# A change to a kernel

A Trainium2 kernel in Tile. Each change is traced through the code before it is run; then its result is given, and at the end why.

## The inputs

The reference program's inputs, by name, type and shape:

~~~text
L0_attn_x: float32 [2, 2048, 256]
L0_attn_Wq: float32 [256, 256]
L0_attn_bq: float32 [256]
L0_attn_Wk: float32 [256, 256]
L0_attn_bk: float32 [256]
L0_attn_Wv: float32 [256, 256]
L0_attn_bv: float32 [256]
L0_attn_Wo: float32 [256, 256]
L0_attn_bo: float32 [256]
L0_ffn_wqkv: float32 [2, 256, 1536]
L0_ffn_q_scale: float32 [2, 64]
L0_ffn_k_scale: float32 [2, 64]
L0_ffn_wo: float32 [2, 512, 256]
L0_ffn_ln_g: float32 [2, 256]
L0_ffn_ln_b: float32 [2, 256]
L0_ffn_w1: float32 [2, 256, 1364]
L0_ffn_b1: float32 [2, 1364]
L0_ffn_w2: float32 [2, 682, 256]
L0_ffn_b2: float32 [2, 256]
~~~

## The kernel

This version passes the check below. Parts that the changes do not touch are left out, as marked.

~~~python
# ... lines 1 to 3 stand in the diff
import concourse.bass as bass
import concourse.tile as tile
from concourse import mybir
from concourse.masks import make_identity
from concourse._compat import with_exitstack
F32 = mybir.dt.float32
F32R = mybir.dt.float32r
BF16 = mybir.dt.bfloat16
AF = mybir.ActivationFunctionType
ALU = mybir.AluOpType
AX = mybir.AxisListType
PSUM = bass.MemoryType.PSUM
DRAM = bass.MemoryType.DRAM
P = 128
B, N, C = 2, 2048, 256
NT = N // P
NBLK = N // 512
EPS = 1e-5
H1, D1 = 16, 16
NG = 4
SL = 32
DEPTH = 2
H2, D2 = 8, 64
INNER = H2 * D2
WINDOW = 128
HID = int(C * 4 * 2 / 3)
NHC = (HID + P - 1) // P
HCS = [min(P, HID - k * P) for k in range(NHC)]
MASKED = -1.0e30
W1COLS = 2 * (HID // P) * P + 64 + HCS[-1]
W1CHUNKS = (W1COLS + P - 1) // P
@with_exitstack
def tile_sandwich(
    ctx: ExitStack,
    tc: tile.TileContext,
# ... lines 39 to 45 left out
    wqkv2: bass.AP,
    qks: bass.AP,
    wo2: bass.AP,
# ... lines 49 to 52 left out
    w2: bass.AP,
# ... lines 54 to 57 left out
):
    nc = tc.nc
    xb = x.rearrange("b (k t p) c -> b k p t c", t=4, p=P)
    ob = out.rearrange("b (k t p) c -> b k p t c", t=4, p=P)
    const = ctx.enter_context(tc.tile_pool(name="const", bufs=1))
    small = ctx.enter_context(tc.tile_pool(name="small", bufs=4))
    ident = const.tile([P, P], F32, name="ident")
    make_identity(nc, ident)
    mhalf = const.tile([P, 16], F32, name="mhalf")
    nc.gpsimd.memset(mhalf, -0.5)
    dram = ctx.enter_context(tc.tile_pool(name="dram", bufs=1, space=DRAM))
    res_d = {
        (b, k): dram.tile([P, 4, C], F32, name=f"res_{b}_{k}") for b in range(B) for k in range(NBLK)
    }
    rotary_d = [
        [dram.tile([P, 2, P], F32, name=f"rotary_{l}_{i}") for i in range(NT)] for l in range(DEPTH)
    ]
    def rsqrt(dst, src, n):
        nc.gpsimd.tensor_tensor(dst, src, mhalf[:, :n], ALU.pow)
    def ln_stats(views):
        n = len(views)
        mv = small.tile([P, n, 2], F32, tag="mv", name="mv")
        for t, parts in enumerate(views):
            st = small.tile([P, len(parts), 6], F32, tag="st", name="st")
            for i, v in enumerate(parts):
                nc.vector.bn_stats(st[:, i, :], v)
            nc.vector.bn_aggr(mv[:, t, :], st.rearrange("p a b -> p (a b)"))
        rstd = small.tile([P, n], F32, tag="rstd", name="rstd")
        nc.gpsimd.tensor_scalar(rstd, mv[:, :, 1], EPS, None, ALU.add)
        rsqrt(rstd, rstd, n)
        return [(mv[:, t, 0:1], rstd[:, t : t + 1]) for t in range(n)]
    def ln_apply(dst, src, stat):
        nc.vector.tensor_scalar(dst, src, stat[0], stat[1], ALU.subtract, ALU.mult)
    def products(out, lh, ll, rh, rl, first, last):
        nc.tensor.matmul(out, lh, rh, start=first, stop=False)
        nc.tensor.matmul(out, lh, rl, start=False, stop=False)
        nc.tensor.matmul(out, ll, rh, start=False, stop=last)
    with ExitStack() as sa:
        c1 = sa.enter_context(tc.tile_pool(name="c1", bufs=1))
# ... lines 97 to 99 left out
        ppv = sa.enter_context(tc.tile_pool(name="ppv", bufs=1, space=PSUM))
        def mx(name):
            return pmx.tile([P, 1024], F32, tag="mx", name=name)
        def one(name, dtype=F32):
            return psc.tile([P, 512 if dtype == F32 else 1024], dtype, tag="sc", name=name)
        x00 = w.tile([P, 4, C], F32, tag="xt", name="xt")
        nc.sync.dma_start(x00, xb[0, 0])
        def split_weights(name, src, nk, n):
            hi = c1.tile([P, nk, n], F32R, name=f"{name}h")
            lo = c1.tile([P, nk, n], F32R, name=f"{name}l")
            sv = src.rearrange("(k p) o -> p k o", p=P)
            for o in range(0, n, 256):
                raw = w.tile([P, nk, 256], F32, tag="raw", name="raw", bufs=1)
# ... lines 113 to 123 left out
        woh, wol = split_weights("wo1", wo1, 2, C)
# ... lines 125 to 142 left out
        def project(b, k):
            if (b, k) == (0, 0):
                xt = x00
            else:
                xt = w.tile([P, 4, C], F32, tag="xt", name="xt")
# ... lines 148 to 150 left out
            stats = ln_stats([[xt[:, t, :]] for t in range(4)])
# ... lines 152 to 157 left out
            for c in range(2):
                tp = one("tp")
# ... lines 160 to 166 left out
            for t in range(4):
                pv = one("pv0")[:, :C]
# ... lines 169 to 216 left out
                    parts = w.tile([P, 3, 512], BF16, tag="parts", name="parts", bufs=3)
# ... lines 218 to 233 left out
        def load_keys(b, g, i, blocks=range(NBLK)):
# ... lines 235 to 247 left out
        def row_max():
            for u, (b, g, k) in enumerate(units):
                q, keys = qs[u], ks[(4 * b + g) % 2]
                pm = w.tile([P, 4, 4, 2], F32, tag="pm", name="pm")
                for t in range(4):
                    for j in range(4):
                        for half in range(2):
                            sc = mx("sm")
# ... lines 256 to 268 left out
        def finish_max(u, pm):
            nm = small.tile([P, 16], F32, tag="nm", name="nm")
# ... lines 271 to 291 left out
        def attend():
            def values(u, s, pe, pv):
                b, g, k = units[u]
                for j in range(4):
                    h = 4 * g + j
                    nc.tensor.matmul(
                        pv[SL * j : SL * (j + 1), :],
                        va[b, s][:, 17 * h : 17 * h + SL],
                        pe[:, j, :],
                        start=(s == 0),
                        stop=(s == NT - 1),
                    )
                if s == NT - 1:
                    collect(u, pv)
            waiting = None
            for u, (b, g, k) in enumerate(units):
                q, keys = qs[u], ks[(4 * b + g) % 2]
                pv = ppv.tile([P, 512], F32, tag="pv", name="pv")
                for s in range(NT):
                    pe = w.tile([P, 4, 512], F32, tag="pe", name="pe", bufs=2)
                    for j in range(4):
                        sc = one("se")
# ... lines 314 to 318 left out
                    if waiting is not None:
                        values(*waiting)
                    waiting = (u, s, pe, pv)
                    if (u, s) == (len(units) - 1, NT - 1):
                        values(*waiting)
# ... lines 324 to 335 left out
        def close_block(b, k):
            xt = w.tile([P, 4, C], F32, tag="xt", name="xt")
            nc.sync.dma_start(xt, xb[b, k])
            rs = small.tile([P, 64], F32, tag="rs1", name="rs1", bufs=2)
# ... lines 340 to 350 left out
            rb = w.tile([P, 2, 512], F32, tag="rb1", name="rb1", bufs=1)
            nc.sync.dma_start(rb, rd.rearrange("c p t -> p c t"))
            oh = w.tile([P, 2, 512], F32R, tag="xh", name="oh", bufs=1)
            ol = w.tile([P, 2, 512], F32R, tag="xl", name="ol", bufs=1)
# ... lines 355 to 362 left out
            for t in range(4):
                py = one("py")[:, :C]
                for c in range(2):
                    products(
# ... lines 367 to 370 left out
                        wol[:, c, :],
# ... lines 372 to 374 left out
                nc.vector.tensor_tensor(y[:, t, :], py, bo, ALU.add)
                yield
            stats = ln_stats([[y[:, t, :]] for t in range(4)])
            for t in range(4):
                ln_apply(y[:, t, :], y[:, t, :], stats[t])
                yield
            nc.gpsimd.tensor_tensor(y, y, xt, ALU.add)
            nc.sync.dma_start(res_d[b, k], y)
        LEAD = 20
        for k in range(NBLK):
            for _ in project(0, k):
                pass
# ... lines 387 to 392 left out
        for _ in range(LEAD):
            next(maxima)
        load_keys(0, 1, 1)
        def rotary_tables(l):
            sc = w.tile([P, 2, 2, 32], F32, tag="qks", name="qks")
            nc.sync.dma_start(sc.rearrange("p s e f -> p (s e f)"), qks[l].partition_broadcast(P))
            for h in range(0, NT, 8):
                for i, src in enumerate((xpos_c, xpos_s)):
                    tab = w.tile([P, 8, 2, 2, 32], F32, tag="xt", name="tab")
                    nc.sync.dma_start(
                        tab.rearrange("p t s e f -> p t (s e f)"),
                        src[h * P : (h + 8) * P].rearrange("(t p) f -> p t f", p=P),
                    )
                    for s in range(2):
                        for e in range(2):
                            f = e if i == 0 else 1 - e
                            nc.gpsimd.tensor_tensor(
                                tab[:, :, s, e, :],
                                tab[:, :, s, e, :],
                                sc[:, s, f : f + 1, :].to_broadcast([P, 8, 32]),
                                ALU.mult,
                            )
                    for t in range(8):
                        nc.sync.dma_start(
                            rotary_d[l][h + t][:, i, :],
                            tab[:, t].rearrange("p s e f -> p (s e f)"),
                        )
                    yield
        def side_work():
            for l in range(DEPTH):
                for _ in rotary_tables(l):
                    yield
                    yield
            for k in range(NBLK):
                for _ in project(1, k):
                    yield
                    yield
                    yield
# ... lines 431 to 433 left out
        for _ in attend():
            n += 1
            next(maxima, None)
            if n % NT == 0:
                u = n // NT - 1
                b, g, k = units[u]
                if g == NG - 1:
                    closing.append((n + 4, close_block(b, k)))
            if n % (4 * NT) == 1 and n > 1:
                i = n // (4 * NT) + 1
                if i == NG:
                    for _ in side:
                        pass
                if i < B * NG:
                    load_keys(i // NG, i % NG, i % 2)
            if (n + LEAD + 8) // NT >= loaded and loaded < len(units):
                load_queries(loaded)
                loaded += 1
            if n > 2 * NT:
                next(side, None)
            if closing and n >= closing[0][0]:
                if next(closing[0][1], True):
                    closing.pop(0)
        for _, steps in closing:
            for _ in steps:
# ... lines 459 to 474 stand in the diff
    def block():
        return w.tile([P, 4, C], F32, tag="xb", name="xb", bufs=3)
    zero = c2.tile([1, C], F32, name="zero")
    nc.gpsimd.memset(zero, 0.0)
    mid_d = {
        (l, b, k): dram.tile([513, C], F32, name=f"mid_{l}_{b}_{k}")
        for l in range(DEPTH)
        for b in range(B)
        for k in range(NBLK)
    }
    end_d = {
        (b, k): dram.tile([512, C], F32, name=f"end_{b}_{k}") for b in range(B) for k in range(NBLK)
    }
    mask = c2.tile([P, 2 * P], F32, name="mask")
    nc.gpsimd.memset(mask, 0.0)
    nc.gpsimd.affine_select(
        mask[:, 0:P], mask[:, 0:P], pattern=[[1, P]], compare_op=ALU.is_ge, fill=MASKED, base=0,
        channel_multiplier=-1,
    )
    nc.gpsimd.affine_select(
        mask[:, P:], mask[:, P:], pattern=[[-1, P]], compare_op=ALU.is_ge, fill=MASKED, base=0,
        channel_multiplier=1,
    )
    def raw_columns(src, nk, n, step):
# ... lines 499 to 517 stand in the diff
        bias1 = c2.tile([P, W1CHUNKS], F32, tag="b1", name=f"b1_{l}")
        nc.sync.dma_start(bias1, b1[l])
# ... lines 520 to 526 stand in the diff
                for c in range(2):
                    nc.tensor.matmul(
# ... lines 529 to 811 stand in the diff
                        hT[1][:, c, 0:512],
# ... lines 813 to 838 stand in the diff
                    f2l[:n, m, :],
# ... lines 840 to 887 stand in the diff
    )
    f = np.arange(n, dtype=np.float32)[:, None] * inv[None, :]
    return np.cos(f).astype(np.float32), np.sin(f).astype(np.float32)
def _tables():
    cos, sin = _rotary(N, D1)
    rope1 = np.stack([np.repeat(cos.T, H1, axis=0), np.repeat(sin.T, H1, axis=0)], axis=1)
    cos, sin = _rotary(N, D2)
    half = np.arange(0, D2, 2, dtype=np.float32)
    base = (half + 0.4 * D2) / (1.4 * D2)
    power = (np.arange(N, dtype=np.float32) - N // 2) / float(WINDOW // 2)
    scale = base[None, :].astype(np.float64) ** power[:, None]
    c, s = [], []
    for f in (8.0 * scale, 1.0 / scale):
        c += [cos * f, cos * f]
        s += [-sin * f, sin * f]
    return {
        "rope1": rope1.astype(np.float32),
        "xpos_c": np.concatenate(c, axis=1).astype(np.float32),
        "xpos_s": np.concatenate(s, axis=1).astype(np.float32),
    }
def _laid_out(a):
    d = {k: np.asarray(v) for k, v in a.items()}
    f32 = np.float32
    full, rest = HID // P * P, HCS[-1]
    hidden = lambda v: np.concatenate(
        [v[..., :full], v[..., HID : HID + full], v[..., full:HID],
         np.zeros(v.shape[:-1] + (64 - rest,), f32), v[..., HID + full :]],
        axis=-1,
    )
    b1 = np.zeros((DEPTH, W1CHUNKS * P), f32)
    b1[:, :W1COLS] = hidden(d["L0_ffn_b1"])
    by_half = lambda v: np.moveaxis(v.reshape(H1, 2, D1 // 2, -1), 0, 2).reshape(v.shape)
    per_partition = lambda v: np.swapaxes(v.reshape(DEPTH, 2, P), 1, 2)
    return {
# ... lines 922 to 932 left out
        "wqkv2": d["L0_ffn_wqkv"],
        "qks": np.concatenate([d["L0_ffn_q_scale"], d["L0_ffn_k_scale"]], axis=1),
        "wo2": d["L0_ffn_wo"],
        "lng": per_partition(d["L0_ffn_ln_g"]),
        "lnb": per_partition(d["L0_ffn_ln_b"]),
        "w1": hidden(d["L0_ffn_w1"]),
        "b1": np.swapaxes(b1.reshape(DEPTH, W1CHUNKS, P), 1, 2),
        "w2": d["L0_ffn_w2"],
        "b2": d["L0_ffn_b2"],
        "xpos_c": None,
        "xpos_s": None,
    }
def kernel(**inputs):
    import concourse.bacc as bacc
    from concourse.bass_utils import run_bass_kernel_spmd
    nc = bacc.Bacc("TRN2", target_bir_lowering=False, num_devices=1)
    laid, tables = _laid_out(inputs), _tables()
    arrays, args = {}, []
    for name, a in laid.items():
        a = np.ascontiguousarray(tables[name] if a is None else a)
        arrays[f"in_{name}"] = a
        args.append(
# ... lines 955 to 961 stand in the diff
~~~

## The check

Each version is built for the chip and then run in the instruction-level simulator with its race detector on. The run must end, and the outputs must be finite and agree with the reference within bounds. A version can fail by a data race, a semaphore race, a deadlock, NaN or inf, wrong values, a read of memory that it has not written, or a refusal by the build. The simulator fills memory that was never written with NaN and refuses most reads of bytes that still belong to an earlier tile. Tile gives a tile its slot at its first write; tiles of one tag take their slots in the order in which the code first writes them, while other ready work may be reordered; a deadlock over slots is found when the kernel is built.

## Change 1, to the kernel above

~~~diff
--- before.py
+++ after.py
@@ -1,3 +1,4 @@
+import heapq
 import math
 from contextlib import ExitStack
 import numpy as np
@@ -459,16 +460,13 @@
                 pass
     c2 = ctx.enter_context(tc.tile_pool(name="c2", bufs=1))
     w = ctx.enter_context(tc.tile_pool(name="w_b", bufs=2))
-    pbig = ctx.enter_context(tc.tile_pool(name="pbig_b", bufs=3, space=PSUM))
-    psm = ctx.enter_context(tc.tile_pool(name="psm_b", bufs=2, space=PSUM))
-    def big(name):
-        return pbig.tile([P, 2, 512], F32, tag="big", name=name)
+    psm = ctx.enter_context(tc.tile_pool(name="psm_b", bufs=8, space=PSUM))
     def one(name):
         return psm.tile([P, 512], F32, tag="sm", name=name)
     def work(name):
-        return w.tile([P, 1024], F32, tag="w4", name=name, bufs=11)
+        return w.tile([P, 1024], F32, tag="w4", name=name, bufs=10)
     def half(name, dtype=F32):
-        return w.tile([P, 512], dtype, tag="half", name=name, bufs=16)
+        return w.tile([P, 512], dtype, tag="half", name=name, bufs=17)
     def split(hi, lo, src, eng=nc.vector):
         nc.scalar.copy(hi, src)
         eng.tensor_tensor(lo, src, hi.bitcast(F32), ALU.subtract)
@@ -499,19 +497,27 @@
         sv = src.rearrange("(k p) o -> p k o", p=P)
         for o in range(0, n, step):
             m = min(step, n - o)
-            raw = work("raw")
-            raw = raw[:, : nk * m].rearrange("p (k o) -> p k o", k=nk)
+            raw = work("raw")[:, : nk * m].rearrange("p (k o) -> p k o", k=nk)
             nc.sync.dma_start(raw, sv[:, :, o : o + m])
             yield o, m, raw
-    def load_attn_weights(l):
+    weights = {}
+    def load_attn_weights(l, pace):
         wq = [c2.tile([P, 2, 3 * INNER], F32R, tag=f"wqkv2{s}", name=f"wqkv2{s}_{l}") for s in "hl"]
-        for o, m, raw in raw_columns(wqkv2[l], 2, 3 * INNER, 512):
-            split(wq[0][:, :, o : o + m], wq[1][:, :, o : o + m], raw)
         wo = [c2.tile([P, 4, C], F32R, tag=f"wo2{s}", name=f"wo2{s}_{l}") for s in "hl"]
-        for o, m, raw in raw_columns(wo2[l], 4, C, 256):
+        weights["attn", l] = wq, wo
+        t = 0.0
+        for n in (1, 0, 2):
+            sv = wqkv2[l][:, n * INNER : (n + 1) * INNER]
+            for _, _, raw in raw_columns(sv, 2, INNER, INNER):
+                yield t + 4.0
+                cols = slice(n * INNER, (n + 1) * INNER)
+                split(wq[0][:, :, cols], wq[1][:, :, cols], raw)
+                t += pace
+                yield t
+        for _, _, raw in raw_columns(wo2[l], 4, C, C):
+            yield t + 4.0
             split(wo[0], wo[1], raw)
-        return wq, wo
-    def load_ffn_weights(l):
+    def load_ffn_weights(l, pace):
         gb = c2.tile([P, 4], F32, tag="gb", name=f"gb_{l}")
         nc.sync.dma_start(gb[:, 0:2], lng[l])
         nc.sync.dma_start(gb[:, 2:4], lnb[l])
@@ -520,7 +526,11 @@
         bias2 = c2.tile([P, C], F32, tag="b2", name=f"b2_{l}")
         nc.sync.dma_start(bias2, b2[l].partition_broadcast(P))
         f1 = [c2.tile([P, 2, W1COLS], F32R, tag=f"w1{s}", name=f"w1{s}_{l}") for s in "hl"]
+        f2 = [c2.tile([P, NHC, C], F32R, tag=f"w2{s}", name=f"w2{s}_{l}") for s in "hl"]
+        weights["ffn", l] = f1, f2, bias1, bias2
+        t = 0.0
         for o, m, raw in raw_columns(w1[l], 2, W1COLS, 512):
+            yield t + 4.0
             pb = one("pb")
             for i in range(0, m, P):
                 n = min(P, m - i)
@@ -529,283 +539,351 @@
                         pb[:n, i // P : i // P + 1], raw[:, c, i : i + n], gb[:, 2 + c : 3 + c],
                         start=(c == 0), stop=(c == 1),
                     )
+            yield t + 6.0
+            for i in range(0, m, P):
+                n = min(P, m - i)
                 j = (o + i) // P
                 nc.vector.tensor_tensor(
                     bias1[:n, j : j + 1], bias1[:n, j : j + 1], pb[:n, i // P : i // P + 1], ALU.add
                 )
             for c in range(2):
                 nc.vector.tensor_scalar(raw[:, c, :], raw[:, c, :], gb[:, c : c + 1], None, ALU.mult)
+            yield t + 8.0
             split(f1[0][:, :, o : o + m], f1[1][:, :, o : o + m], raw)
-        f2 = [c2.tile([P, NHC, C], F32R, tag=f"w2{s}", name=f"w2{s}_{l}") for s in "hl"]
-        full = HID // P
+            t += pace
+            yield t
+        full, rest = HID // P, HCS[-1]
         for o in range(0, full, 4):
             m = min(4, full - o)
             for _, _, raw in raw_columns(w2[l, o * P : (o + m) * P], m, C, C):
+                yield t + 4.0
                 split(f2[0][:, o : o + m, :], f2[1][:, o : o + m, :], raw)
-        rest = HCS[-1]
+                t += pace
+                yield t
         raw = work("raw")
         nc.sync.dma_start(raw[:rest, :C], w2[l, full * P :])
+        yield t + 4.0
         split(f2[0][:rest, full, :], f2[1][:rest, full, :], raw[:rest, :C])
-        return f1, f2, bias1, bias2
+    ENGINES = {getattr(mybir.EngineType, e) for e in ("PE", "Activation", "DVE", "Pool")}
+    FFN_PERIOD, FFN_START = 23.4, 24.0
+    TO_FFN, TO_ATTN = 13.0, -3.0
+    PERIOD = 13.0
+    SCHEDULE = dict(
+        k=0.0, sqk=1.65, ck=2.13, lenk=2.48, pk=3.63, q=4.94, nk=5.6, sink=6.2, cosk=6.55,
+        cq=6.59, sqq=7.07, sinq=7.42, cosq=7.78, lenq=8.09, ak=8.89, pq=9.24, aq=9.49, v=9.62,
+        tk=10.96, cv=11.27, tq=11.43, kh=11.75, qh=12.23, kl=12.58, ql=13.18, s1=14.33, m1=16.28,
+        x10=18.18, x11=18.77, x12=20.55, x13=21.14, s0=21.28, rc1=23.09, m0=23.19, n1=23.86,
+        x00=25.71, x01=26.3, x02=26.89, x03=28.61, rc0=30.83, d1=33.36, ea1=34.73, eb1=35.21,
+        E1=37.91, n0=38.72, d0=41.68, ea0=42.91, eb0=43.39, E0=45.27, oh=48.69, ol=50.74, F=55.59,
+        res=57.25,
+    )
+    def merged(strands):
+        heap = [(t, n, t, g) for n, (t, g) in enumerate(strands)]
+        heapq.heapify(heap)
+        while heap:
+            _, n, t, g = heapq.heappop(heap)
+            after = next(g, None)
+            if after is not None:
+                heapq.heappush(heap, (t + after, n, t, g))
     KR = 4
-    kring = [c2.tile([P, 4, KR * P], F32R, name=f"kring{s}") for s in "hl"]
-    def transposed(xb, k, before):
+    kring = [c2.tile([P, 4, (KR + 1) * P], F32R, name=f"kring{s}") for s in "hl"]
+    def open_block(l, b, k, blocks):
+        xb = block()
+        if l == 0:
+            nc.sync.dma_start(xb, res_d[b, k])
+            yield 4.0
+            stats = ln_stats([[xb[:, t, :]] for t in range(4)])
+            yield 9.0
+            for t in range(4):
+                ln_apply(xb[:, t, :], xb[:, t, :], stats[t])
+        else:
+            nc.sync.dma_start(xb, end_d[b, k].rearrange("(t p) c -> p t c", p=P))
         xT = [w.tile([P, 2, 513], F32R, tag=f"xT{s}", name=f"xT{s}") for s in "hl"]
+        blocks[b, k] = xb, xT
         for c in range(2):
+            yield 12.0 + 2.0 * c
             tp = one("tpx")
             for t in range(4):
                 nc.tensor.transpose(
                     tp[:, t * P : (t + 1) * P], xb[:, t, c * P : (c + 1) * P], ident
                 )
-            split(xT[0][:, c, 1:], xT[1][:, c, 1:], tp)
+            yield 13.0 + 2.0 * c
+            nc.scalar.copy(xT[0][:, c, 1:], tp)
+            yield 13.7 + 2.0 * c
+            nc.vector.tensor_tensor(xT[1][:, c, 1:], tp, xT[0][:, c, 1:].bitcast(F32), ALU.subtract)
         for s in range(2):
             if k == 0:
                 nc.gpsimd.memset(xT[s][:, 1, 0:1].bitcast(F32), 0.0)
             else:
-                nc.gpsimd.tensor_copy(xT[s][:, 1, 0:1], before[s][:, 1, 512:513])
-        return xT
-    def front(l, i, weights, xT, made):
-        (wqh, wql), _ = weights
-        tab = w.tile([P, 2, 2, 2, 32], F32, tag="tab", name="tab", bufs=3)
+                nc.gpsimd.tensor_copy(xT[s][:, 1, 0:1], blocks[b, k - 1][1][s][:, 1, 512:513])
+    def close_attention(l, b, k, blocks):
+        xb, _ = blocks[b, k]
+        m = mid_d[l, b, k]
+        nc.sync.dma_start(m[1:].rearrange("(t p) c -> p t c", p=P), xb)
+        if k == 0:
+            nc.sync.dma_start(m[0:1], zero)
+        if k + 1 < NBLK:
+            nc.sync.dma_start(mid_d[l, b, k + 1][0:1], xb[P - 1 : P, 3, :])
+        return
+        yield
+    def window(l, b, i, blocks, made):
+        (wqh, wql), (woh, wol) = weights["attn", l]
+        xb, xT = blocks[b, i // 4]
+        xt = xb[:, i % 4, :]
+        tab = w.tile([P, 2, 2, 2, 32], F32, tag="tab", name="tab", bufs=4)
         nc.sync.dma_start(tab.rearrange("p a s e f -> p (a s e f)"), rotary_d[l][i])
         o = (i % 4) * P
         hT = [(xT[s][:, 0, o + 1 : o + 1 + P], xT[s][:, 1, o : o + P]) for s in range(2)]
-        def project(out, s):
+        cols = [slice(s * INNER, (s + 1) * INNER) for s in range(2)]
+        heads = [slice(s * H2, (s + 1) * H2) for s in range(2)]
+        ss = small.tile([P, 2 * H2], F32, tag="ss", name="ss")
+        rn = small.tile([P, 2 * H2], F32, tag="rn", name="rn")
+        rs = small.tile([P, H2], F32, tag="rs", name="rs")
+        mxs = small.tile([P, H2], F32, tag="mxs", name="mxs")
+        nm = small.tile([P, H2], F32, tag="nm2", name="nm2")
+        j0 = 0 if i > 0 else 1
+        lo = j0 * P
+        slot = i % KR + 1
+        made[b, i] = {}
+        at = {}
+        def get(name, make):
+            if name not in at:
+                at[name] = make(name)
+            return at[name]
+        def ps(name):
+            return get(name, one)
+        def tile4(name):
+            return get(name, work)
+        def by_head(t, s):
+            return t[:, cols[s]].rearrange("p (h d) -> p h d", d=D2)
+        def project(s):
             o = s * INNER
             for c in range(2):
                 products(
-                    out, hT[0][c], hT[1][c], wqh[:, c, o : o + INNER], wql[:, c, o : o + INNER],
-                    c == 0, c == 1,
-                )
-        pqk = big("pqk")
-        for s in range(2):
-            project(pqk[:, s, :], s)
-        yield
-        pv = one("pv")
-        project(pv, 2)
-        v = half("v")
-        nc.scalar.copy(v, pv)
-        sq = work("sq")
-        nc.scalar.activation(sq, pqk.rearrange("p s o -> p (s o)"), AF.Square)
-        ss = small.tile([P, 2 * H2], F32, tag="ss", name="ss")
-        nc.vector.tensor_reduce(ss, sq.rearrange("p (h d) -> p h d", d=D2), AX.X, ALU.add)
-        rn = small.tile([P, 2 * H2], F32, tag="rn", name="rn")
-        nc.gpsimd.tensor_scalar(rn, ss, 1e-24, None, ALU.max)
-        rsqrt(rn, rn, 2 * H2)
-        qn = work("qn")
-        nc.scalar.copy(qn[:, :INNER], pqk[:, 0, :])
-        nc.vector.tensor_tensor(
-            qn[:, INNER:].rearrange("p (h d) -> p h d", d=D2),
-            pqk[:, 1, :].rearrange("p (h d) -> p h d", d=D2),
-            rn[:, H2:].rearrange("p (h o) -> p h o", o=1).to_broadcast([P, H2, D2]),
-            ALU.mult,
-        )
-        ra = work("ra")
-        rb = work("rb")
-        qn4 = qn.rearrange("p (s h d) -> p s h d", s=2, d=D2)
-        ra4 = ra.rearrange("p (s h d) -> p s h d", s=2, d=D2)
-        rb4 = rb.rearrange("p (s h d) -> p s h d", s=2, d=D2)
-        for s in range(2):
+                    ps(f"p{s}"), hT[0][c], hT[1][c],
+                    wqh[:, c, o : o + INNER], wql[:, c, o : o + INNER], c == 0, c == 1,
+                )
+        def square(s):
+            nc.scalar.activation(tile4("sq")[:, cols[s]], ps(f"p{s}"), AF.Square)
+        def copy(s):
+            nc.scalar.copy(tile4("qk")[:, cols[s]], ps(f"p{s}"))
+        def copy_v():
+            v = half("v")
+            nc.scalar.copy(v, ps("p2"))
+            made[b, i]["v"] = v
+        def lengths(s):
+            nc.vector.tensor_reduce(ss[:, heads[s]], by_head(at["sq"], s), AX.X, ALU.add)
+            nc.vector.tensor_scalar(ss[:, heads[s]], ss[:, heads[s]], 1e-24, None, ALU.max)
+        def inverse(s):
+            rsqrt(rn[:, heads[s]], ss[:, heads[s]], H2)
+        def normalize_k():
+            nc.vector.tensor_tensor(
+                by_head(at["qk"], 1),
+                by_head(at["qk"], 1),
+                rn[:, heads[1]].rearrange("p (h o) -> p h o", o=1).to_broadcast([P, H2, D2]),
+                ALU.mult,
+            )
+        def cosines(s):
             nc.gpsimd.tensor_tensor(
-                ra4[:, s],
-                qn4[:, s],
+                by_head(tile4("ra"), s),
+                by_head(at["qk"], s),
                 tab[:, 0, s].rearrange("p e f -> p (e f)").rearrange("p (o f) -> p o f", o=1)
                 .to_broadcast([P, H2, D2]),
                 ALU.mult,
             )
+        def sines(s):
             for e in range(2):
                 nc.vector.tensor_tensor(
-                    rb4[:, s, :, 32 * e : 32 * e + 32],
-                    qn4[:, s, :, 32 - 32 * e : 64 - 32 * e],
+                    by_head(tile4("rb"), s)[:, :, 32 * e : 32 * e + 32],
+                    by_head(at["qk"], s)[:, :, 32 - 32 * e : 64 - 32 * e],
                     tab[:, 1, s, e : e + 1, :].to_broadcast([P, H2, 32]),
                     ALU.mult,
                 )
-            nc.gpsimd.tensor_tensor(ra4[:, s], ra4[:, s], rb4[:, s], ALU.add)
-        made.update(v=v, rn=rn)
-        yield
-        tqk = big("tqk").rearrange("p s (a q) -> p s a q", q=P)
-        for a in range(8):
-            nc.tensor.transpose(tqk[:, a // 4, a % 4, :], ra[:, a * P : (a + 1) * P], ident)
-        qT = [half(f"qT{s}", F32R).rearrange("p (a q) -> p a q", q=P) for s in "hl"]
-        split(qT[0], qT[1], tqk[:, 0])
-        o = (i % KR) * P
-        split(kring[0][:, :, o : o + P], kring[1][:, :, o : o + P], tqk[:, 1])
-        made.update(qT=qT)
-    def back(xt, i, weights, own, before):
-        _, (woh, wol) = weights
-        qT, rn = own["qT"], own["rn"]
-        j0 = 0 if i > 0 else 1
-        lo = j0 * P
-        vals = (before["v"] if i > 0 else None, own["v"])
-        slot = i % KR
-        if i == 0:
-            runs = [(P, 0, P)]
-        elif slot > 0:
-            runs = [(0, (slot - 1) * P, 2 * P)]
-        else:
-            runs = [(0, (KR - 1) * P, P), (P, 0, P)]
-        rs = small.tile([P, H2], F32, tag="rs", name="rs")
-        mxs = small.tile([P, H2], F32, tag="mxs", name="mxs")
-        nm = small.tile([P, H2], F32, tag="nm2", name="nm2")
-        e4s = []
-        for hf in range(2):
-            sc = big("sc").rearrange("p par (pl k) -> p (par pl) k", pl=2)
-            for pl in range(2):
-                for par in range(2):
-                    o = D2 * par
-                    a = 2 * hf + pl
-                    for to, fr, n in runs:
-                        products(
-                            sc[:, 2 * par + pl, to : to + n],
-                            qT[0][o : o + D2, a, :],
-                            qT[1][o : o + D2, a, :],
-                            kring[0][o : o + D2, a, fr : fr + n],
-                            kring[1][o : o + D2, a, fr : fr + n],
-                            True,
-                            True,
-                        )
-            e4 = work("e4").rearrange("p (a k) -> p a k", a=4)
-            e4s.append(e4)
-            for pl in range(2):
-                for par in range(2):
-                    a, h = 2 * par + pl, 4 * hf + 2 * pl + par
-                    nc.vector.tensor_tensor_reduce(
-                        out=e4[:, a, lo:], in0=sc[:, a, lo:], in1=mask[:, lo:], scale=1.0,
-                        scalar=MASKED, op0=ALU.add, op1=ALU.max, accum_out=mxs[:, h : h + 1],
-                    )
+        def rotated(s):
+            nc.vector.tensor_tensor(
+                at["ra"][:, cols[s]], at["ra"][:, cols[s]], at["rb"][:, cols[s]], ALU.add
+            )
+        def transpose(s):
+            for a in range(4):
+                o = s * INNER + a * P
+                nc.tensor.transpose(ps(f"t{s}")[:, a * P : (a + 1) * P], at["ra"][:, o : o + P], ident)
+        def parts(s):
+            if s == 0:
+                return [
+                    get(f"qT{e}", lambda name: half(name, F32R)).rearrange("p (a q) -> p a q", q=P)
+                    for e in "hl"
+                ]
+            return [t[:, :, slot * P : (slot + 1) * P] for t in kring]
+        def turned(s):
+            return at[f"t{s}"].rearrange("p (a q) -> p a q", q=P)
+        def upper(s):
+            nc.scalar.copy(parts(s)[0], turned(s))
+        def lower(s):
+            hi, lo_ = parts(s)
+            nc.vector.tensor_tensor(lo_, turned(s), hi.bitcast(F32), ALU.subtract)
+            if s == 1 and slot == KR:
+                for t in kring:
+                    nc.vector.tensor_copy(t[:, :, 0:P], t[:, :, KR * P :])
+        order = [(pl, par) for pl in range(2) for par in range(2)]
+        def scores(hf):
+            q = parts(0)
+            for pl, par in order:
+                o = D2 * par
+                pair = 2 * hf + pl
+                sc = ps(f"s{hf}{par}")
+                keys = slice((slot - 1 + j0) * P, (slot + 1) * P)
+                products(
+                    sc[:, pl * 2 * P + lo : (pl + 1) * 2 * P],
+                    q[0][o : o + D2, pair, :],
+                    q[1][o : o + D2, pair, :],
+                    kring[0][o : o + D2, pair, keys],
+                    kring[1][o : o + D2, pair, keys],
+                    True,
+                    True,
+                )
+        def e4(hf):
+            return tile4(f"e{hf}").rearrange("p (a k) -> p a k", a=4)
+        def masked(hf):
+            for pl, par in order:
+                h = 4 * hf + 2 * pl + par
+                nc.vector.tensor_tensor_reduce(
+                    out=e4(hf)[:, 2 * pl + par, lo:],
+                    in0=at[f"s{hf}{par}"][:, pl * 2 * P + lo : (pl + 1) * 2 * P],
+                    in1=mask[:, lo:],
+                    scale=1.0,
+                    scalar=MASKED,
+                    op0=ALU.add,
+                    op1=ALU.max,
+                    accum_out=mxs[:, h : h + 1],
+                )
             hs = slice(4 * hf, 4 * hf + 4)
             nc.vector.scalar_tensor_tensor(
                 nm[:, hs], mxs[:, hs], -1.0, rn[:, hs], ALU.mult, ALU.mult
             )
-            for pl in range(2):
-                for par in range(2):
-                    a, h = 2 * par + pl, 4 * hf + 2 * pl + par
-                    nc.scalar.activation(
-                        e4[:, a, lo:],
-                        e4[:, a, lo:],
-                        AF.Exp,
-                        bias=nm[:, h : h + 1],
-                        scale=rn[:, h : h + 1],
-                        accum_out=rs[:, 4 * hf + a : 4 * hf + a + 1],
-                    )
+        def exponential(h):
+            nc.scalar.activation(
+                e4(h // 4)[:, h % 4, lo:],
+                e4(h // 4)[:, h % 4, lo:],
+                AF.Exp,
+                bias=nm[:, h : h + 1],
+                scale=rn[:, h : h + 1],
+                accum_out=rs[:, h : h + 1],
+            )
+        def one_over_sums(hf):
+            hs = slice(4 * hf, 4 * hf + 4)
             nc.vector.reciprocal(rs[:, hs], rs[:, hs])
+        def normalize(hf):
+            hs = slice(4 * hf, 4 * hf + 4)
             nc.gpsimd.tensor_tensor(
-                e4[:, :, lo:],
-                e4[:, :, lo:],
+                e4(hf)[:, :, lo:],
+                e4(hf)[:, :, lo:],
                 rs[:, hs].rearrange("p (a o) -> p a o", o=1).to_broadcast([P, 4, 2 * P - lo]),
                 ALU.mult,
             )
-            yield
-        po = one("po").rearrange("p (a q) -> p a q", q=P)
-        for hf in range(2):
-            e4 = e4s[hf]
-            tpe = big("tpe").rearrange("p s (a q) -> p (s a) q", q=P).rearrange(
-                "p (a j) q -> p a j q", j=2
-            )
-            eT = work("eT").rearrange("p (a j q) -> p a j q", a=4, j=2)
+        def transpose_weights(hf):
             for a in range(4):
                 for j in range(j0, 2):
-                    nc.tensor.transpose(tpe[:, a, j, :], e4[:, a, j * P : (j + 1) * P], ident)
-            copy = nc.scalar.copy if hf == 0 else nc.vector.tensor_copy
-            copy(eT[:, :, j0:, :], tpe[:, :, j0:, :])
+                    nc.tensor.transpose(
+                        ps(f"w{hf}{a // 2}")[:, (a % 2 * 2 + j) * P : (a % 2 * 2 + j + 1) * P],
+                        e4(hf)[:, a, j * P : (j + 1) * P],
+                        ident,
+                    )
+        def copy_weights(hf, x):
+            eT = tile4(f"eT{hf}")[:, x * 512 : (x + 1) * 512].rearrange("p (a k) -> p a k", a=2)
+            pw = at[f"w{hf}{x}"].rearrange("p (a k) -> p a k", a=2)
+            nc.scalar.copy(eT[:, :, lo:], pw[:, :, lo:])
+        def values(hf):
             for pl in range(2):
                 for j in range(j0, 2):
                     for par in range(2):
-                        a, h = 2 * par + pl, 4 * hf + 2 * pl + par
+                        a, h = 2 * pl + par, 4 * hf + 2 * pl + par
+                        o = (2 * hf + pl) * P
                         nc.tensor.matmul(
-                            po[D2 * par : D2 * par + D2, 2 * hf + pl, :],
-                            vals[j][:, h * D2 : (h + 1) * D2],
-                            eT[:, a, j, :],
+                            ps("o")[D2 * par : D2 * par + D2, o : o + P],
+                            made[b, i - 1 + j]["v"][:, h * D2 : (h + 1) * D2],
+                            at[f"eT{hf}"][:, (2 * a + j) * P : (2 * a + j + 1) * P],
                             start=(j == j0),
                             stop=(j == 1),
                         )
-            yield
-        oT = [half(f"oT{s}", F32R).rearrange("p (a q) -> p a q", q=P) for s in "hl"]
-        split(oT[0], oT[1], po)
-        py = one("py")
-        for a in range(4):
-            products(
-                py[:, :C], oT[0][:, a, :], oT[1][:, a, :], woh[:, a, :], wol[:, a, :],
-                a == 0, a == 3,
-            )
-        nc.vector.tensor_tensor(xt, xt, py[:, :C], ALU.add)
-    def local_attention(l, weights):
-        made = {}
-        behind = iter(())
-        def done(b, k, xb):
-            m = mid_d[l, b, k]
-            nc.sync.dma_start(m[1:].rearrange("(t p) c -> p t c", p=P), xb)
-            if k == 0:
-                nc.sync.dma_start(m[0:1], zero)
-            if k + 1 < NBLK:
-                nc.sync.dma_start(mid_d[l, b, k + 1][0:1], xb[P - 1 : P, 3, :])
-        for b in range(B):
-            xT = xb = None
-            for i in range(NT):
-                made[b, i] = {}
-                last = xb
-                if i % 4 == 0:
-                    xb = block()
-                    if l == 0:
-                        nc.sync.dma_start(xb, res_d[b, i // 4])
-                        stats = ln_stats([[xb[:, t, :]] for t in range(4)])
-                        for t in range(4):
-                            ln_apply(xb[:, t, :], xb[:, t, :], stats[t])
-                    else:
-                        nc.sync.dma_start(
-                            xb, end_d[b, i // 4].rearrange("(t p) c -> p t c", p=P)
-                        )
-                    xT = transposed(xb, i // 4, xT)
-                next(behind, None)
-                for _ in front(l, i, weights, xT, made[b, i]):
-                    next(behind, None)
-                for _ in behind:
-                    pass
-                if i % 4 == 0 and i > 0:
-                    done(b, i // 4 - 1, last)
-                elif i == 0 and b > 0:
-                    done(b - 1, NBLK - 1, tail)
-                behind = back(xb[:, i % 4, :], i, weights, made[b, i], made.get((b, i - 1)))
-            tail = xb
-        for _ in behind:
-            pass
-        done(B - 1, NBLK - 1, tail)
-    def ahead_of(l, b, k):
+        def o_parts():
+            return [get(f"oT{e}", lambda name: half(name, F32R)) for e in "hl"]
+        def o_upper():
+            nc.scalar.copy(o_parts()[0], at["o"])
+        def o_lower():
+            hi, lo_ = o_parts()
+            nc.vector.tensor_tensor(lo_, at["o"], hi.bitcast(F32), ALU.subtract)
+        def project_out():
+            hi, lo_ = o_parts()
+            for a in range(4):
+                products(
+                    ps("y")[:, :C], hi[:, a * P : (a + 1) * P], lo_[:, a * P : (a + 1) * P],
+                    woh[:, a, :], wol[:, a, :], a == 0, a == 3,
+                )
+        def residual():
+            nc.vector.tensor_tensor(xt, xt, at["y"][:, :C], ALU.add)
+        pieces = dict(
+            k=(project, 1), q=(project, 0), v=(project, 2), sqk=(square, 1), sqq=(square, 0),
+            ck=(copy, 1), cq=(copy, 0), cv=(copy_v,), lenk=(lengths, 1), lenq=(lengths, 0),
+            pk=(inverse, 1), pq=(inverse, 0), nk=(normalize_k,), cosk=(cosines, 1),
+            cosq=(cosines, 0), sink=(sines, 1), sinq=(sines, 0), ak=(rotated, 1), aq=(rotated, 0),
+            tk=(transpose, 1), tq=(transpose, 0), kh=(upper, 1), qh=(upper, 0), kl=(lower, 1),
+            ql=(lower, 0), s0=(scores, 0), s1=(scores, 1), m0=(masked, 0), m1=(masked, 1),
+            rc0=(one_over_sums, 0), rc1=(one_over_sums, 1), n0=(normalize, 0), n1=(normalize, 1),
+            d0=(transpose_weights, 0), d1=(transpose_weights, 1), ea0=(copy_weights, 0, 0),
+            eb0=(copy_weights, 0, 1), ea1=(copy_weights, 1, 0), eb1=(copy_weights, 1, 1),
+            E0=(values, 0), E1=(values, 1), oh=(o_upper,), ol=(o_lower,), F=(project_out,),
+            res=(residual,),
+        )
+        for h in range(H2):
+            pieces[f"x{h // 4}{h % 4}"] = (exponential, h)
+        assert set(pieces) == set(SCHEDULE)
+        for name in sorted(pieces, key=SCHEDULE.get):
+            yield SCHEDULE[name]
+            f, *args = pieces[name]
+            f(*args)
+    def feed_forward(l, b, k):
         m = mid_d[l, b, k]
         xb = block()
         nc.sync.dma_start(xb, m[1:].rearrange("(t p) c -> p t c", p=P))
         sh = half("sh").rearrange("p (t c) -> p t c", t=4)
         nc.sync.dma_start(sh, m[0:512, C // 2 :].rearrange("(t p) c -> p t c", p=P))
-        return xb, sh
-    def feed_forward_in(xb, sh):
+        yield 4.0
         stats = ln_stats([[xb[:, t, : C // 2], sh[:, t, :]] for t in range(4)])
-        tps = [one(f"tph{c}") for c in range(2)]
+        yield 9.0
         hn = work("hn").rearrange("p (t c) -> p t c", t=4)
         for t in range(4):
             ln_apply(hn[:, t, : C // 2], xb[:, t, : C // 2], stats[t])
             ln_apply(hn[:, t, C // 2 :], sh[:, t, :], stats[t])
-            for c in range(2):
+        hT = [w.tile([P, 2, 513], F32R, tag=f"xT{s}", name=f"hT{s}") for s in "hl"]
+        t0 = FFN_START - FFN_PERIOD + 13.0
+        tps = []
+        for c in range(2):
+            yield t0 + 0.44 * c
+            tps.append(one("tph"))
+            for t in range(4):
                 nc.tensor.transpose(
                     tps[c][:, t * P : (t + 1) * P], hn[:, t, c * P : (c + 1) * P], ident
                 )
-        hT = [w.tile([P, 2, 513], F32R, tag=f"xT{s}", name=f"hT{s}") for s in "hl"]
         for c in range(2):
-            split(hT[0][:, c, 0:512], hT[1][:, c, 0:512], tps[c])
-        return hT
-    def feed_forward(xb, weights, hT):
-        (f1h, f1l), (f2h, f2l), bias1, bias2 = weights
+            yield t0 + 1.0 + c
+            nc.scalar.copy(hT[0][:, c, 0:512], tps[c])
+            yield t0 + 1.8 + c
+            nc.vector.tensor_tensor(
+                hT[1][:, c, 0:512], tps[c], hT[0][:, c, 0:512].bitcast(F32), ALU.subtract
+            )
+        (f1h, f1l), (f2h, f2l), bias1, bias2 = weights["ffn", l]
         hid = []
-        for m in range(NHC):
-            n = HCS[m]
-            pag = big("pag")
+        pags, ghs = {}, {}
+        def inner(m):
             if m < NHC - 1:
                 cols = [(m * P, P), ((NHC - 1 + m) * P, P)]
             else:
                 cols = [(2 * m * P, W1COLS - 2 * m * P)]
+            pags[m] = [one(f"pag{s}") for s in range(len(cols))]
             for s, (o, width) in enumerate(cols):
                 for c in range(2):
                     products(
-                        pag[:width, s, :],
+                        pags[m][s][:width],
                         f1h[:, c, o : o + width],
                         f1l[:, c, o : o + width],
                         hT[0][:, c, 0:512],
@@ -813,26 +891,37 @@
                         c == 0,
                         c == 1,
                     )
-            gh = work("gh")
-            ge, hr = gh[:, 0:512], gh[:, 512:]
+        def gated(m):
+            n = HCS[m]
+            ghs[m] = work("gh")
             if m < NHC - 1:
-                gate, gb = pag[:, 1, :], bias1[:, NHC - 1 + m : NHC + m]
-                up, ub = pag[:, 0, :], bias1[:, m : m + 1]
+                gate, gb = pags[m][1], bias1[:, NHC - 1 + m : NHC + m]
             else:
-                gate, gb = pag[64 : 64 + n, 0, :], bias1[64 : 64 + n, 2 * m : 2 * m + 1]
-                up, ub = pag[:n, 0, :], bias1[:n, 2 * m : 2 * m + 1]
-            nc.scalar.activation(ge[:n], gate, AF.Gelu, bias=gb)
-            nc.vector.scalar_tensor_tensor(hr[:n], up, ub, ge[:n], ALU.add, ALU.mult)
-            hh, hl = half("hh", F32R), half("hl", F32R)
-            split(hh[:n], hl[:n], hr[:n], nc.gpsimd)
-            hid.append((hh, hl))
-            yield
-        for t in range(4):
-            py = one("pf")
+                gate, gb = pags[m][0][64 : 64 + n], bias1[64 : 64 + n, 2 * m : 2 * m + 1]
+            nc.scalar.activation(ghs[m][:n, 0:512], gate, AF.Gelu, bias=gb)
+        def upward(m):
+            n = HCS[m]
+            o = m if m < NHC - 1 else 2 * m
+            nc.vector.scalar_tensor_tensor(
+                ghs[m][:n, 512:], pags[m][0][:n], bias1[:n, o : o + 1], ghs[m][:n, 0:512],
+                ALU.add, ALU.mult,
+            )
+        def hidden_upper(m):
+            n = HCS[m]
+            hid.append((half("hh", F32R), half("hl", F32R)))
+            nc.scalar.copy(hid[m][0][:n], ghs[m][:n, 512:])
+        def hidden_lower(m):
+            n = HCS[m]
+            nc.gpsimd.tensor_tensor(
+                hid[m][1][:n], ghs[m][:n, 512:], hid[m][0][:n].bitcast(F32), ALU.subtract
+            )
+        pys = {}
+        def outer(t):
+            pys[t] = one("pf")
             for m in range(NHC):
                 n = HCS[m]
                 products(
-                    py[:, :C],
+                    pys[t][:, :C],
                     hid[m][0][:n, t * P : (t + 1) * P],
                     hid[m][1][:n, t * P : (t + 1) * P],
                     f2h[:n, m, :],
@@ -840,48 +929,65 @@
                     m == 0,
                     m == NHC - 1,
                 )
-            nc.vector.tensor_tensor(xb[:, t, :], xb[:, t, :], py[:, :C], ALU.add)
+        def residual(t):
+            nc.vector.tensor_tensor(xb[:, t, :], xb[:, t, :], pys[t][:, :C], ALU.add)
+        def bias(t):
             nc.gpsimd.tensor_tensor(xb[:, t, :], xb[:, t, :], bias2, ALU.add)
-            yield
-    def finish(b, k, xb):
+        plan = []
+        for m in range(NHC):
+            t0 = 2.6 * m + (0.0 if m < 2 else 8.8)
+            t1 = t0 + (2.6 if m < NHC - 1 else 1.3)
+            plan += [(t0, inner, m), (t1 + 0.2, gated, m), (t1 + 1.0, upward, m)]
+            plan += [(t1 + 1.9, hidden_upper, m), (t1 + 2.6, hidden_lower, m)]
+        for t in range(4):
+            t0 = FFN_PERIOD + 5.2 + 1.97 * t
+            plan += [(t0, outer, t), (t0 + 2.3, residual, t), (t0 + 2.9, bias, t)]
+        for t, f, x in sorted(plan, key=lambda p: p[0]):
+            yield FFN_START + t
+            f(x)
+        yield FFN_START + FFN_PERIOD + 17.0
+        if l < DEPTH - 1:
+            nc.sync.dma_start(end_d[b, k].rearrange("(t p) c -> p t c", p=P), xb)
+            return
         r = work("resb").rearrange("p (t c) -> p t c", c=C)
         nc.sync.dma_start(r, res_d[b, k])
         stats = ln_stats([[xb[:, t, :]] for t in range(4)])
+        yield FFN_START + FFN_PERIOD + 21.0
         for t in range(4):
             ln_apply(xb[:, t, :], xb[:, t, :], stats[t])
+        for t in range(4):
             nc.gpsimd.tensor_tensor(r[:, t, :], r[:, t, :], xb[:, t, :], ALU.add)
+        yield FFN_START + FFN_PERIOD + 26.0
         nc.sync.dma_start(ob[b, k], r)
-    attn_weights = load_attn_weights(0)
+    strands = []
+    start = 0.0
+    strands.append((-30.0, load_attn_weights(0, 2.0)))
+    ffn_weights_from = 30.0
     for l in range(DEPTH):
-        if l == 0:
-            ffn_weights = load_ffn_weights(l)
-        local_attention(l, attn_weights)
+        strands.append((ffn_weights_from, load_ffn_weights(l, 20.0)))
+        blocks, made = {}, {}
+        for b in range(B):
+            for i in range(NT):
+                t = start + (b * NT + i) * PERIOD
+                if i % 4 == 0:
+                    strands.append((t - 18.0, open_block(l, b, i // 4, blocks)))
+                strands.append((t, window(l, b, i, blocks, made)))
+                if i % 4 == 3:
+                    strands.append(
+                        (t + SCHEDULE["res"] + 0.1, close_attention(l, b, i // 4, blocks))
+                    )
+        start += B * NT * PERIOD
         if l + 1 < DEPTH:
-            attn_weights = load_attn_weights(l + 1)
-        blocks = [(b, k) for b in range(B) for k in range(NBLK)]
-        xb, sh = ahead_of(l, *blocks[0])
-        ahead = feed_forward(xb, ffn_weights, feed_forward_in(xb, sh))
-        next(ahead)
-        next(ahead)
-        for n, (b, k) in enumerate(blocks):
-            now, cur = ahead, xb
-            if n + 1 < len(blocks):
-                xb, sh = ahead_of(l, *blocks[n + 1])
-                hT = feed_forward_in(xb, sh)
-            for _ in range(NHC - 2):
-                next(now)
-            if n + 1 < len(blocks):
-                ahead = feed_forward(xb, ffn_weights, hT)
-                next(ahead)
-                next(ahead)
-            for _ in now:
-                pass
-            if l == DEPTH - 1:
-                finish(b, k, cur)
-            else:
-                nc.sync.dma_start(end_d[b, k].rearrange("(t p) c -> p t c", p=P), cur)
-        if l + 1 < DEPTH:
-            ffn_weights = load_ffn_weights(l + 1)
+            strands.append((start + 20.0, load_attn_weights(l + 1, 20.0)))
+        start += TO_FFN
+        for n in range(B * NBLK):
+            strands.append(
+                (start + n * FFN_PERIOD - FFN_START, feed_forward(l, n // NBLK, n % NBLK))
+            )
+        start += B * NBLK * FFN_PERIOD + TO_ATTN
+        ffn_weights_from = start + 20.0
+    with tc.manual_schedule(engines=ENGINES):
+        merged(strands)
 def _rotary(n, d):
     inv = (1.0 / np.float32(10000.0) ** (np.arange(0, d, 2, dtype=np.float32) / np.float32(d))).astype(
         np.float32
@@ -955,7 +1061,7 @@
             nc.dram_tensor(f"in_{name}", a.shape, mybir.dt.from_np(a.dtype), kind="ExternalInput").ap()
         )
     args.append(nc.dram_tensor("out_0", (B, N, C), F32, kind="ExternalOutput").ap())
-    with tile.TileContext(nc) as tc:
+    with tile.TileContext(nc, schedule_with_timeline_sim=True) as tc:
         tile_sandwich(tc, *args)
     r = run_bass_kernel_spmd(nc, [arrays], core_ids=[0])
     return r.results[0]["out_0"]
~~~

### Trace

1. Hunks in order.
 - `import heapq`.
 - Pools: `pbig` (3 tiles of 2 banks) plus `psm` (2) become `psm` with `bufs=8`; "w4" goes 11 to 10, "half" 16 to 17.
 - Weight loaders become generators with a `weights` dict; raw chunks go through "w4", `pb` through "sm".
 - `kring` gains one P-wide slot; "tab" 3 to 4.
 - Attention is cut into pieces timed by `SCHEDULE`.
 - `feed_forward` becomes a timed strand using "xb", "xT", "half", "w4", "sm".
 - `merged(strands)` runs under `tc.manual_schedule(engines=ENGINES)` for PE, Activation, DVE and Pool.
 - `TileContext` gets `schedule_with_timeline_sim=True`.
 - The printed `block()` keeps tag "xb" with `bufs=3`.

2. PSUM space. 8 tiles of [P,512] F32 are 2 KiB each, one bank each: 8 banks. The first phase's PSUM pools sit in `with ExitStack() as sa`; the second-phase pools are opened on `ctx` at outer indentation. The space fits.

3. How the strands order code. `merged` pushes `(t + after, n, t, g)`, so each yield is relative to the strand's own start. A strand's first piece runs at its `t`. For the four listed engines this trace order is what the manual schedule names.

4. "sm" occupancy in attention, modulo 13. `p1` [0,2.13]; `p0` [4.94,7.07]; `p2` [9.62,11.27]; `t1` [10.96,12.58]; `t0` [11.43,13.18]; `s1` pair [1.33,3.28]; `s0` pair [8.28,10.19]; `d1` pair [7.36,9.21]; `d0` pair [2.68,4.39]; `o` nearly always; `y` [3.59,5.25]; `tpx` [7,8.7] and [9,10.7]. At 8.3 this is s0 2 + d1 2 + o 1 + tpx 1 = 6, with `pb` 7. It stays at or under 8.

5. "sm" in the feed-forward. HID = 682, NHC = 6, HCS[-1] = 42, W1COLS = 1386. `pag` pairs start at 0, 2.6, 14, 16.6, 19.2, then one bank at 21.8; `tph` adds 2. The steady peak is 4. At the handover from attention, around 15.7 after its nominal end, m0 2 + m1 2 + d0 2 + o 1 = 7. No overflow.

6. "half" occupancy. In the feed-forward, modulo 23.4: the previous block's twelve `hh`/`hl` live until 11.11, the new m0 and m1 give four from 7.8, and `sh` lives until 8.4: 12 + 4 + 1 = 17, exactly `bufs=17`. Attention needs v 4 + qT 2 + oT 2 = 8. This fits with nothing to spare.

7. "w4" in attention peaks at 7 near 6.6 (two e1, one e0, sq, qk, rb, ra), plus at most a raw chunk or two from the loaders: under 10. "xT": an attention block's pair runs from t-5 to t+49.7, period 52, so two suffice; the last attention pair dies at 364 + 48.62 = 412.62, while the first `hT` is written at 405 + 14.6 = 419.6.

8. `kring`. `slot = i % KR + 1`; keys run from `(slot - 1 + j0) * P`. Window 3 writes slot 4, and `lower` copies it to slot 0 after both parts are written. Window 4 reads slots 0 and 1. Window 0 has j0 = 1 and skips slot 0, so nothing unwritten is read. Head order changes to `a = 2*pl + par` in the mask, the exponential, `rs[:, h]`, the weight transposes and `values` alike, so it agrees.

9. Accumulation. Each `scores` run opens and closes its group before the next in that bank. In `values`, the two `par` groups open together lie on partitions 0-63 and 64-127, different quadrants. The Trainium skill says a first matmul clears bits only over the bank and the quadrants it writes, so neither clears the other's.

10. "xb", steady state. Attention block: loaded at t-18, closed at t + 39 + 57.35; three blocks at period 52 fit. Feed-forward block: strand start to +64.4 (layer 0) or +68.4 (layer 1); 3 × 23.4 = 70.2. Three fit.

11. "xb", handover in layer 0. Do three slots still suffice? The last window starts at 31 × 13 = 403; its `residual` is at 403 + 57.25 = 460.25 and `close_attention` at 460.35. Attention's nominal end is 416, and `start += TO_FFN` gives 429. Feed-forward strands begin at 429 + 23.4n - 24: 405, 428.4, 451.8.
 - At 405: blocks (1,2) (closing 408.35), (1,3) and ffn0: 3.
 - At 428.4: (1,3), ffn0, ffn1: 3.
 - At 451.8: (1,3) lives until 460.35, ffn0 until 405 + 64.4 = 469.4, ffn1 later still; ffn2's `block()` is a fourth.

12. Does the fourth merely wait? Its first write is `nc.sync.dma_start(xb, m[1:]...)`, and SP is not in `ENGINES`, so that load alone could be delayed past the closing store. But ffn2's `yield 4.0` puts its `ln_stats` at 455.8, and `nc.vector.bn_stats` reads that `xb`. On DVE this stands before `nc.vector.tensor_tensor(xt, xt, at["y"][:, :C], ALU.add)` of window 31 at 460.25.
 - bn_stats(ffn2) needs the load; the load needs a slot.
 - The earliest slot comes from (1,3), released after its store to `mid_d`, which needs the residual on DVE.
 - That residual is behind bn_stats(ffn2) in DVE order.
 - The other slots do not help: ffn0's last `residual` is at 405 + 24 + 36.81 = 465.81 on DVE, also behind, and ffn1's is later.
 The cycle is closed.

13. Remaining places. Return to attention: the layer-1 start is 429 + 187.2 - 3 = 613.2; the first block loads at 595.2, with ffn6 (to 609.8) and ffn7 live: 3, fits. Layer-1 weights begin at 633.2, after the last `bias` read at 429 + 163.8 + 37.41 = 630.21. Layer 1's own handover repeats step 11's spacing.

14. SBUF: kring +4 KiB, half +2, tab +1, w4 -4: net +3 KiB per partition. The total cannot be formed from the printed lines.

15. Weighing. Values, PSUM groups and the other tags hold. The fault met first is the "xb" handover: four live blocks for three slots, with the DVE order fixed so that the reader of the fourth precedes the writer that frees one. The scheduler should find no way on while the kernel is built. The one doubt is whether the manual schedule is strict about trace order on DVE. Forecast: deadlock.

Verdict before the run: it deadlocks (chance of passing: 24 in 100).

### Result

The version deadlocked.

~~~text
DeadlockException: Deadlock detected!
Tile b1_1_24503 (needed by I-24504, InstDMACopy from kernel.py::525) is waiting for a slot of tag 'b1' of pool 'c2' (bufs=1); all of that tag's slots are held by b1_0_16361.
Tile b2_1_24505 (needed by I-24506, InstDMACopy from kernel.py::527) is waiting for a slot of tag 'b2' of pool 'c2' (bufs=1); all of that tag's slots are held by b2_0_16363.
Tile xb_22508 (needed by I-22509, InstDMACopy from kernel.py::847) is waiting for a slot of tag 'xb' (without tag= or offset=, a tile's tag is its name) of pool 'w_b' (bufs=3); all of that tag's slots are held by xb_21048, xb_21923, xb_22237.
Tile tab_24924 (needed by I-24925, InstDMACopy from kernel.py::634) is waiting for a slot of tag 'tab' (without tag= or offset=, a tile's tag is its name) of pool 'w_b' (bufs=4); all of that tag's slots are held by tab_24264, tab_24417, tab_24586, tab_24727.
If the tiles on a line above must be live at the same time, raise bufs= for their tag or give some of them another tag.
  line 1064, in kernel: with tile.TileContext(nc, schedule_with_timeline_sim=True) as tc:
~~~

## Trying a fix

Steps 11 and 12 found this. The message's xb_22508, wanted at kernel.py::525's fellow line 847, is ffn2's block; xb_21048, xb_21923 and xb_22237 are block (1,3), ffn0 and ffn1. The b1, b2 and tab lines follow from it. Moving TO_FFN restores three live blocks without SBUF.

~~~diff
--- before.py
+++ after.py
@@ -567,5 +567,5 @@
     ENGINES = {getattr(mybir.EngineType, e) for e in ("PE", "Activation", "DVE", "Pool")}
     FFN_PERIOD, FFN_START = 23.4, 24.0
-    TO_FFN, TO_ATTN = 13.0, -3.0
+    TO_FFN, TO_ATTN = 22.0, -3.0
     PERIOD = 13.0
     SCHEDULE = dict(
~~~

The feed-forward now starts at 438, so ffn2 asks for its block at 460.8, after close_attention at 460.35; ffn3 asks at 484.2, after ffn0's end at 478.4. Layer 1 repeats the spacing, and the return to attention keeps its own. At the handover "sm" needs at most 6 of 8, "half" and "w4" no more than before. Another deadlock, or a fault in values that this one hid, remains possible. Chance of passing: 80 in 100.

The patched version passed the check.

The pass confirms that giving the last attention block time to close before the third feed-forward block ends the deadlock, in both layers; the patched version was not run on a chip. The patch cures the fault and gives up 9 units of planned overlap per layer. The margin is 0.45. "wanted at kernel.py::525's fellow line 847" is muddled: line 847 is the load of `xb`, line 525 that of `b1`.

## Why change 1 failed

The rule, seen in the message, is that a tile waits until a slot of its tag is released; `manual_schedule` keeps DVE in trace order, so no later instruction can free that slot first. Before the change there was no manual schedule, and `done(B - 1, NBLK - 1, tail)` stood at the end of `local_attention`, ahead of the first `ahead_of` of the feed-forward.

On a chip. The build stops while the instructions are being ordered, so no program exists and nothing reaches a chip.

The trace in hindsight. The forecast of a deadlock was right, and steps 11 and 12 decided it; the recount agrees.

Step 5 misses the peak of the handover: its "m0 2 + m1 2 + d0 2 + o 1 = 7" holds at 431.7, but the count rises by one later. At 445.6 the banks are m2 2, m3 2, window 31's d0 2, its `o` 1 and window 30's `y` 1: eight, just `bufs=8`. In the patched version the feed-forward pieces come 9 later, and the tail from 438 on needs five.

Step 13 says "Layer-1 weights begin at 633.2"; that holds for the feed-forward weights, while the attention weights' strand starts at 416 + 20 = 436.

The deadlock settles step 15's doubt about trace order on DVE. Step 14 could not total SBUF; this error names slots of tags, not a lack of space, and the patch adds no tile.

To carry over. When a hand-timed schedule fixes engine order, add up the live tiles of each tag at the handover between phases as well as in steady state, and check whether the reader of the tile that must wait stands, on one engine, before the instruction that frees a slot.
